# A change to a kernel

A Trainium2 kernel in raw Bass. Each change is traced through the code before it is run; then its result is given, and at the end why.

## The inputs

From the reference program:

~~~python
kernel_name = 'mk_adaln_ffn_d1_seqx_r2_a35757'
_drawn_inputs = setup_inputs
def setup_inputs(seed: int=0):
    np.random.seed(seed)
    _w = jnp.asarray
    def _rec_inputs():
        import jax
        import jax.numpy as jnp
        _rk = jax.random.key(seed)
        x = 0.5 + 0.2887 * jax.random.normal(jax.random.fold_in(_rk, 1), (8, 1024, 512), jnp.float32)
        _lenS = 1024 - jax.random.randint(jax.random.fold_in(_rk, 7), (8,), 0, max(1, 1024 // 4) + 1, jnp.int32)
        _lenS2 = 1024 - jax.random.randint(jax.random.fold_in(_rk, 8), (8,), 0, max(1, 1024 // 4) + 1, jnp.int32)
        condB_zX = jax.random.uniform(jax.random.fold_in(_rk, 11), (8,), jnp.float32, 0.0, 0.983423)
        condB_zY = jax.random.uniform(jax.random.fold_in(_rk, 12), (8,), jnp.float32, 0.0, 0.979075)
        condB_zR = jax.random.uniform(jax.random.fold_in(_rk, 13), (8,), jnp.float32, 0.0, 0.9968)
        return (x, condB_zX, condB_zY, condB_zR)
    x, condB_zX, condB_zY, condB_zR = _rec_inputs()
    def _L0_cond_setup():
        import jax, jax.numpy as jnp
        import numpy as np
        key = jax.random.key(seed)
        k1, k2, k3, k4 = jax.random.split(key, 4)
        B, H, W = (64, 512, 512)
        return {'y': jax.random.uniform(k1, (B, H, W), dtype=jnp.float32), 'zX': jax.random.uniform(k2, (B, 1), dtype=jnp.float32), 'zY': jax.random.uniform(k3, (B, 1), dtype=jnp.float32), 'zR': jax.random.uniform(k4, (B, 1), dtype=jnp.float32), 'dx': 1, 'dy': 1}
    _L0_cond_all = _L0_cond_setup()
    _L0_cond_in = {k: v for k, v in _L0_cond_all.items() if k in ()}
    del _L0_cond_all
    def _L0_ffn_setup():
        import jax, jax.numpy as jnp
        import numpy as np
        LORA_DIM = 16
        LORA_TOKEN_INDEX = 1
        B, S, D, H = (4, 1024, 512, 2048)
        key = jax.random.key(seed)
        ks = jax.random.split(key, 6)
        x = jax.random.normal(ks[0], (B, S, D), dtype=jnp.float32)
        W1 = jax.random.normal(ks[1], (H, D), dtype=jnp.float32) * 0.02
        b1 = jnp.zeros((H,), dtype=jnp.float32)
        W2 = jax.random.normal(ks[2], (D, H), dtype=jnp.float32) * 0.02
        b2 = jnp.zeros((D,), dtype=jnp.float32)
        scale = jnp.asarray(0.001, dtype=jnp.float32)
        return {'x': x, 'W1': W1, 'b1': b1, 'W2': W2, 'b2': b2, 'scale': scale}
    _L0_ffn_all = _L0_ffn_setup()
    _L0_ffn_in = {k: v for k, v in _L0_ffn_all.items() if k in ('W1', 'b1', 'W2', 'b2', 'scale')}
    del _L0_ffn_all
    return {'x': x, 'condB_zX': condB_zX, 'condB_zY': condB_zY, 'condB_zR': condB_zR, 'L0_ffn_W1': _L0_ffn_in['W1'], 'L0_ffn_b1': _L0_ffn_in['b1'], 'L0_ffn_W2': _L0_ffn_in['W2'], 'L0_ffn_b2': _L0_ffn_in['b2'], 'L0_ffn_scale': _L0_ffn_in['scale']}
def setup_inputs(seed=0):
    import zlib
    import numpy as np
    out = dict(_drawn_inputs(seed))
    spreads = {'L0_ffn_b1': (0.0, 0.1), 'L0_ffn_b2': (0.0, 0.1)}
    factors = {'condB_zR': 3.461}
    for name, (base, spread) in spreads.items():
        noise = np.random.default_rng([zlib.crc32(name.encode()), seed]).standard_normal(out[name].shape)
        drawn = base * np.exp(spread * noise) if base else spread * noise
        out[name] = jnp.asarray(drawn.astype(out[name].dtype))
    for name, factor in factors.items():
        out[name] = (out[name] * factor).astype(out[name].dtype)
    return out
~~~

## The kernel

This version passes the check below. Parts that the changes do not touch are left out, as marked.

~~~python
import concourse.bass as bass
from concourse import mybir
from contextlib import ExitStack
def adaln_ffn_kernel(nc: bass.Bass, xT, x, z, w1, b1, w2, b2, scale, out):
    f32 = mybir.dt.float32
    f32r = mybir.dt.float32r
    ALU = mybir.AluOpType
    ACT = mybir.ActivationFunctionType
    B, S, D = 8, 1024, 512
    NK, NI = 16, 8
    SP, DP = S + 2, D + 2
    EP = nc.dram_tensor("ep_scratch", (B * 8, D), f32, kind="Internal").ap()
    UV = nc.dram_tensor("uv_scratch", (NI, 2, 128, 512), f32, kind="Internal").ap()
    TD = nc.dram_tensor("td_scratch", (NI, 128, 512), f32, kind="Internal").ap()
    ctx = ExitStack()
    with ctx:
        def sb(name, shape, dt=f32):
# ... lines 18 to 29 stand in the diff
        W1l = sb("W1l", [128, 2, 5, 256], f32r)
        y12 = [sb("y1", [128, 4, 512]), sb("y2", [128, 4, 512])]
        SS = sb("SS", [128, 2, 512])
        X = sb("X", [128, 6, 130])
        R1 = sb("R1", [128, 2, 4, 256])
        Ts = sb("Ts", [128, 4, 256])
        UVs = sb("UVs", [128, 4, 512])
        W2s = sb("W2s", [128, 2, 512])
        xr = sb("xr", [128, 4, 512])
        EB1 = sb("EB1", [128, 256])
        EB2 = sb("EB2", [128, 4, 128])
        XS = sb("XS", [128, 6, 18])
        SC = sb("SC", [128, 2, 4, 8])
        b1t = sb("b1t", [128, NK])
        scr = sb("scr", [128, 4, 8])
        wz = sb("wz", [128, 256], mybir.dt.bfloat16)
        junk = sb("junk", [128, 1])
        zt = sb("zt", [128, B, 3])
        zc = sb("zc", [128, 2, B])
        zn = sb("zn", [64, 6])
        po = [ctx.enter_context(nc.psum_tensor(f"po{t}", [128, 512], f32)) for t in range(4)]
        ph = [ctx.enter_context(nc.psum_tensor(f"ph{t}", [128, 512], f32)) for t in range(4)]
        y1, y2 = y12
        N = xr[0:64, 0:3, :]
# ... lines 54 to 59 left out
        class Engine:
            def __init__(self, name):
                self.sem, self.plan = sem(name), []
            def put(self, when, emit, *after):
                mark = Mark(self.sem)
                self.plan.append((when, len(self.plan), emit, after, mark))
                return mark
            def settle(self):
                self.plan.sort(key=lambda q: q[:2])
                n = 0
                for _, _, emit, _, mark in self.plan:
# ... lines 71 to 73 left out
            def run(self, e):
                seen = {}
                for _, _, emit, after, mark in self.plan:
                    for m in after:
                        if isinstance(m, tuple):
                            m = m[0][m[1]]
                        if m is not None and seen.get(m.sem.name, 0) < m.value:
                            e.wait_ge(m.sem, m.value)
                            seen[m.sem.name] = m.value
                    ins = emit(e)
                    if mark.sem is self.sem:
                        ins.then_inc(self.sem, 1)
        class Slot:
            def __init__(self, name):
                self.sem, self.count = sem(name), 0
            def dma(self, eng, when, pairs, *after, **kw):
                self.count += 16 * len(pairs)
                mark = Mark(self.sem, self.count)
                def emit(e):
                    for dst, src in pairs:
                        e.dma_start(dst, src, **kw).then_inc(self.sem, 16)
                eng.plan.append((when, len(eng.plan), emit, after, mark))
                return mark
# ... lines 97 to 103 stand in the diff
        d_us = [Slot("d_us"), Slot("d_vs")]
        d_uv = [Slot(f"d_uv{i}") for i in range(4)]
        d_w = [Slot(f"d_w{i}") for i in range(2)]
        d_xr, d_xa = Slot("d_xr"), Slot("d_xa")
# ... lines 108 to 114 stand in the diff
            return lambda t: bass.AP(t.tensor, d0, list(dims))
        class Marks(dict):
            def at(self, b, *rest):
                return (self, (b, *rest)) if 0 <= b < B else None
        loE, loL, l2E, l2L = Marks(), Marks(), Marks(), Marks()
        hiE, hiL = Marks(), Marks()
        p1, p2, p6, p5, p3, p7, p4 = Marks(), Marks(), Marks(), Marks(), Marks(), Marks(), Marks()
        c11, c22, c21, cpP, cpU, cpV = Marks(), Marks(), Marks(), Marks(), Marks(), Marks()
        stU, stV, ldU, ldV = Marks(), Marks(), Marks(), Marks()
        loB, loT, loQ, tops, stT, ldQ, outer = Marks(), Marks(), Marks(), Marks(), Marks(), Marks(), Marks()
        w2lo, w2hi, w2fold = Marks(), Marks(), Marks()
        ev, stO, ldX = Marks(), Marks(), Marks()
        ytile = Marks()
        ymul, yadd, sten = Marks(), Marks(), Marks()
# ... lines 129 to 157 stand in the diff
        dve.put(us(6.0), lambda e: e.tensor_tensor(nB[:, 1:511], N[:, 1, 0:510], N[:, 1, 2:512], ALU.add), k_N)
        dve.put(us(6.1), lambda e: e.tensor_scalar(nB[:, 0:1], N[:, 1, 1:2], 2.0, None, ALU.mult))
        m = dve.put(us(6.2), lambda e: e.tensor_scalar(nB[:, 511:512], N[:, 1, 510:511], 2.0, None, ALU.mult))
        m2 = dve.put(us(6.3), lambda e: e.tensor_tensor(nW, nW, N[:, 1, :], ALU.mult), m_nw)
        m = dve.put(us(6.4), lambda e: e.scalar_tensor_tensor(nW, nB, zn[:, 0:1], nW, ALU.mult, ALU.add), m2)
        m = dve.put(us(6.5), lambda e: e.scalar_tensor_tensor(nW, nA, zn[:, 1:2], nW, ALU.mult, ALU.add), m, m_na)
# ... lines 164 to 172 stand in the diff
            o, tb = SC[:, b % 2, :, :], scr[:, :, :]
            a = dve.put(when, lambda e: e.tensor_scalar(o, cen, zc[:, 0, b:b + 1], zc[:, 1, b:b + 1],
                                                        ALU.mult, ALU.add), k, m_zc,
                        w2fold.at(b - 2, 15), outer.at(b - 2, 7))
            c = dve.put(when + .1, lambda e: e.tensor_tensor(tb, XS[:, 0:4, 2:17:2], XS[:, 2:6, 2:17:2], ALU.add))
            a = dve.put(when + .2, lambda e: e.tensor_tensor(o, o, cen, ALU.mult), a)
            a = dve.put(when + .3, lambda e: e.scalar_tensor_tensor(o, tb, zt[:, b, 0:1], o, ALU.mult, ALU.add), a)
# ... lines 180 to 239 stand in the diff
            yh, yl, s = (yh0, yl0, slot) if slot < 5 else (yh1, yl1, slot - 5)
            a = act.put(when, lambda e: e.activation(yh[:, s, :, cut], src[:, :, cut], ACT.Copy), free, *after)
            opd[b, slot] = dve.put(when + 5, lambda e: e.tensor_tensor(
                yl[:, s, :, cut], src[:, :, cut], yh[:, s, :, cut].bitcast(f32), ALU.subtract), a)
# ... lines 244 to 255 stand in the diff
                parts(b, w[4] + late, 2, S1, p5.at(b - 1, 7), m1, cut=cut)
                m2 = dve.put(w[5] + late, lambda e, cut=cut: e.tensor_tensor(A11[:, :, cut], A11[:, :, cut], S1[:, :, cut],
                                                                    ALU.subtract), opd.at(b, 0), m1, ytile.at(b, 3), ytile.at(b, 2))
                parts(b, w[6] + late, 3, A11, p6.at(b - 1, 7), m2, cut=cut)
                m4 = dve.put(w[7] + late, lambda e, cut=cut: e.tensor_tensor(A12[:, :, cut], A12[:, :, cut], A11[:, :, cut],
                                                                    ALU.add), opd.at(b, 1), m2)
                parts(b, w[8] + late, 4, A12, p3.at(b - 1, 7), m4, cut=cut)
            addS[b, "S2"] = m2
            addS[b, "S3"] = dve.put(w[3], lambda e: e.scalar_tensor_tensor(A21, A11, -1.0, A22, ALU.mult, ALU.subtract),
                                    m2)
            addS[b, "S4"] = m4
        def operands2(b):
            T = t0(b, 0, 0)
            parts(b, T + 20 if b else T + 20, 5, A21, p7.at(b - 1, 7), addS.at(b, "S3"))
            parts(b, T + 38 if b else T + 38, 6, A22, p4.at(b - 1, 7), ytile.at(b, 7))
# ... lines 271 to 279 stand in the diff
                             256 * (i % 2):256 * (i % 2) + 256].broadcast_to([128, 256]))], k_ep,
# ... lines 281 to 294 stand in the diff
                    R1[:, f, 2 * h:2 * h + 2, 128 * c:128 * c + 128], even.rearrange("p (a q) -> p a q", a=2),
                    ACT.Copy, scale=SC[:, b % 2, cd, j:j + 1]), k, scal.at(b), *free)
            outer[b, i] = m
            k = d_r[f].dma(pool, w[2], [(R1[:, f, :, :].rearrange("p a q -> p (a q)"), w1[i])], m, accum_op=ALU.add)
            past = (b, i - 1) if i else (b - 1, 7)
            m = pool.put(w[3], lambda e: e.tensor_tensor(
                Ts[:, 0:4:2, :], R1[:, f, 0:1, :].broadcast_to([128, 2, 256]), R1[:, f, 1:3, :], ALU.subtract),
                k, stT.at(*past), loT.at(*past), m_ep)
            m = pool.put(w[4], lambda e: e.tensor_tensor(Ts[:, 1, :], Ts[:, 0, :], R1[:, f, 2, :], ALU.subtract), m)
            tops[b, i] = m = pool.put(w[5], lambda e: e.tensor_tensor(Ts[:, 3, :], Ts[:, 1, :], R1[:, f, 3, :],
                                                                        ALU.add), m)
            stT[b, i] = d_ts.dma(sp, w[6], [(TD[i].rearrange("p (a q) -> p a q", a=2), Ts[:, 2:4, :])], m,
                                 ldQ.at(b - 1, i))
            free = p3.at(b, i - 2) if i > 1 else p4.at(b - 1, 0 if i == 0 else 7)
            a = act.put(w[7], lambda e: e.activation(W1h[:, f, 0:3, :], R1[:, f, 1:4, :], ACT.Copy), k, free)
            loB[b, i] = dve.put(w[8], lambda e: e.tensor_tensor(
                W1l[:, f, 0:3, :], R1[:, f, 1:4, :], W1h[:, f, 0:3, :].bitcast(f32), ALU.subtract), a)
            a = act.put(w[9], lambda e: e.activation(W1h[:, f, 3:5, :], Ts[:, 0:2, :], ACT.Copy), m, free)
            loT[b, i] = dve.put(w[10], lambda e: e.tensor_tensor(
                W1l[:, f, 3:5, :], Ts[:, 0:2, :], W1h[:, f, 3:5, :].bitcast(f32), ALU.subtract), a)
        def blk1(i):
            return (0, 0) if i == 0 else (1, 0 if i % 2 else 2)
        def w1_second(b, i):
            T, s = t0(b, 1, i), i % 2
            f, o = blk1(i)
            stage = R1[:, 1, 2 * s:2 * s + 2, :]
            free = [loB.at(b, 7), loT.at(b, 7)] if i < 2 else [loQ.at(b, i - 2)]
            k = ldQ[b, i] = d_t[s].dma(sp, T - 62, [(stage, TD[i].rearrange("p (a q) -> p a q", a=2))], stT.at(b, i), *free)
            a = act.put(T - 34, lambda e: e.activation(W1h[:, f, o:o + 2, :], stage, ACT.Copy), k,
                        p3.at(b, 6) if i == 0 else p3.at(b, 7) if i < 3 else p4.at(b, i - 2))
# ... lines 325 to 352 stand in the diff
                for c in range(2):
                    wc = slice(128 * c, 128 * c + 128)
                    e.matmul(bank[:, :], W1h[:, f, blk, wc], yh[:, s, c, :], start=first and c == 0, stop=False,
                             skip_group_check=not first)
                    e.matmul(bank[:, :], W1h[:, f, blk, wc], yl[:, s, c, :], start=False, stop=False,
                             skip_group_check=not first)
                    mm = e.matmul(bank[:, :], W1l[:, f, blk, wc], yh[:, s, c, :], start=False, stop=c == 1,
                                  skip_group_check=not first)
                return mm
            return pe.put(when, emit, *after)
        def layer2(when, b, h, i, late, tt):
            k = 2 * i + (1 if late == h else 0)
            k = 2 * i + 1 if (late, h) in ((0, 0), (1, 1)) else 2 * i
            def emit(e):
                for t in tt:
                    st = slice(128 * t, 128 * t + 128)
                    first, last = i == 0 and late == 0, i == NI - 1 and late == 1
                    e.matmul(po[t][:, :], gh[:, late, st], W2h[:, k, :], start=first, stop=False)
                    e.matmul(po[t][:, :], gh[:, late, st], W2l[:, k, :], start=False, stop=False)
                    mm = e.matmul(po[t][:, :], gl[:, late, st], W2h[:, k, :], start=False, stop=last)
                return mm
            after = [(loL if late else loE).at(b, h, i), w2lo.at(b, k ^ 1)]
            if i == 0 and late == 0:
                bb, hh = (b, 0) if h else (b - 1, 1)
                after += [ev.at(bb, hh, t) for t in tt]
            return pe.put(when, emit, *after)
        def gelu(b, h, i, late, bank, when, *after):
            k = 2 * i + 1 if (late, h) in ((0, 0), (1, 1)) else 2 * i
            m = act.put(when[0], lambda e: e.activation(bank[:, :], bank[:, :], ACT.Gelu, bias=b1t[:, k:k + 1]),
                        k_b1, *after)
            past = (b, h, i - 1) if i else (b, 0, 7) if h else (b - 1, 1, 7)
            a = act.put(when[1], lambda e: e.activation(gh[:, late, :], bank[:, :], ACT.Copy), m,
                        (l2L if late else l2E).at(*past))
            (loL if late else loE)[b, h, i] = dve.put(when[2], lambda e: e.tensor_tensor(
                gl[:, late, :], bank[:, :], gh[:, late, :].bitcast(f32), ALU.subtract), a)
        def half0(b, i):
            T, f = t0(b, 0, i), i % 2
            X, Y = ph[f], ph[2 + f]
            g = (b - 1, 1, i + 4)
            fx = [loE.at(b, 0, i - 2), loL.at(b, 0, i - 2)] if i > 1 else \
                [loL.at(b - 1, 1, 4 + i), loE.at(b - 1, 1, 6 + i)]
# ... lines 394 to 416 stand in the diff
            su, sv = ((1, 0), (2, 3))[i % 2]
            Z, Q = ph[i % 4], ph[(i + 2) % 4]
            f, o = blk1(i)
            free = c21.at(b, i - 2) if i > 1 else (stU.at(b, 7), stV.at(b, 7))[i]
            ldU[b, i] = d_uv[su].dma(sp, T - (26 if i else 14), [(UVs[:, su, :], UV[i, 0])], stU.at(b, i), free)
            free = c22.at(b, i - 2) if i > 1 else (c11.at(b, 7), c22.at(b - 1, 7))[i]
            ldV[b, i] = d_uv[sv].dma(sp, T - 30, [(UVs[:, sv, :], UV[i, 1])], stV.at(b, i), free)
            fz = [loE.at(b, 0, i + 4), loL.at(b, 0, i + 6)] if i < 2 else [loE.at(b, 0, i + 4), loE.at(b, 1, i - 2)] if i < 4 \
                else [loL.at(b, 1, i - 4), loE.at(b, 1, i - 2)]
            m = p7[b, i] = product(T, Z, f, o, yh1, yl1, 0, True, loQ.at(b, i), opd.at(b, 5), *fz)
            c22[b, i] = dve.put(T + 6, lambda e: e.tensor_tensor(Q[:, :], Z[:, :], UVs[:, sv, :], ALU.add),
                                m, ldV.at(b, i), loE.at(b, 0, i + 6) if i < 2 else loL.at(b, 1, i - 2))
            m = p4[b, i] = product(T + 18, Z, f, o + 1, yh1, yl1, 1, False, loQ.at(b, i), opd.at(b, 6), c22.at(b, i))
            c21[b, i] = dve.put(T + 24, lambda e: e.tensor_tensor(Z[:, :], Z[:, :], UVs[:, su, :], ALU.add),
                                m, ldU.at(b, i))
            gelu(b, 1, i, 0, Q, (T + 11, T + 18.5, T + 23), c22.at(b, i))
            gelu(b, 1, i, 1, Z, (T + 29, T + 36.5, T + 41), c21.at(b, i))
        def l2_of(b, h, i, T, h_next):
            spots = (12, 21, 24, 27) if h_next == 0 else (6, 9, 12, 15)
            for t in range(4):
                l2E[b, h, i] = layer2(T + spots[t], b, h, i, 0, [t])
            w = T + (36 if h_next == 0 else 24)
            if i < NI - 1:
                l2L[b, h, i] = layer2(w, b, h, i, 1, [0, 1, 2, 3])
            else:
                for t in range(4):
                    l2L[b, h, i] = m = layer2(w + 3 * t, b, h, i, 1, [t])
                    ev[b, h, t] = dve.put(w + 3 * t + 3, lambda e, t=t: e.tensor_tensor(
                        xr[:, t, :], po[t][:, :], xr[:, t, :], ALU.add), m, ldX.at(b, h))
# ... lines 446 to 452 stand in the diff
                         k_ep, *[stO.at(bb, hh, t) for t in range(4)],
                         addS.at(b, "S2") if h == 0 else addS.at(b + 1, "S2"),
# ... lines 455 to 465 stand in the diff
            past = (b - 1, 1, 7)
            load_x(b, 0)
            for i in range(NI):
                w1_pair(b, i)
                for n in range(2 * i, 2 * i + 2):
                    w2_tile(b, n)
                half0(b, i)
                if past[0] >= 0:
                    l2_of(*past, t0(b, 0, i), 0)
                past = (b, 0, i)
            if b + 1 < B:
                scalars(b + 1, t0(b, 1, 0) - 20)
                for n in range(8):
                    stencil(b + 1, n)
            for i in range(NI):
                w1_second(b, i)
            if b + 1 < B:
                operands(b + 1)
            load_x(b, 1)
            for i in range(NI):
                half1(b, i)
                l2_of(*past, t0(b, 1, i), 1)
                past = (b, 1, i)
        l2_of(*past, t0(B, 0, 0), 1)
        for q in (pe, act, dve, pool, sp):
            q.settle()
        block = ctx.enter_context(nc.Block())
        @block.sync
        def _(e):
            sp.run(e)
# ... lines 496 to 498 left out
        def _(e):
            pool.run(e)
        @block.tensor
        def _(e):
            pe.run(e)
        @block.scalar
        def _(e):
            act.run(e)
        @block.vector
        def _(e):
            dve.run(e)
_INS = ["xT", "x", "z", "w1", "b1", "w2", "b2", "scale"]
def kernel(x, condB_zX, condB_zY, condB_zR, L0_ffn_W1, L0_ffn_b1, L0_ffn_W2, L0_ffn_b2, L0_ffn_scale):
# ... lines 512 to 518 left out
    w2 = _np.asarray(L0_ffn_W2).reshape(512, 4, 128, 4).transpose(1, 3, 2, 0).reshape(16, 128, 512)
    xT = _np.pad(x.transpose(0, 2, 1), ((0, 0), (1, 1), (1, 1)), mode="reflect")
    data = {
        "xT": xT, "x": x, "z": _np.stack([condB_zX, condB_zY, condB_zR], axis=1),
        "w1": w1, "b1": L0_ffn_b1, "w2": w2, "b2": L0_ffn_b2, "scale": _np.asarray(L0_ffn_scale).reshape(1),
# ... lines 524 to 534 left out
~~~

## The check

Each version is built for the chip and then run in the instruction-level simulator with its race detector on. The run must end, and the outputs must be finite and agree with the reference within bounds. A version can fail by a data race, a semaphore race, a deadlock, NaN or inf, wrong values, a read of memory that it has not written, or a refusal by the build. The simulator fills memory that was never written with NaN and refuses most reads of bytes that still belong to an earlier tile.

## Change 1, to the kernel above

~~~diff
--- before.py
+++ after.py
@@ -18,12 +18,16 @@
             return ctx.enter_context(nc.sbuf_tensor(name, shape, dt))
         def sem(name):
             return ctx.enter_context(nc.semaphore(name))
+        with ExitStack() as early:
+            x0 = early.enter_context(nc.sbuf_tensor("x0", [128, 8, 1024], f32))
+            s0 = early.enter_context(nc.sbuf_tensor("s0", [128, 4, 2, 512], f32))
+            DG = early.enter_context(nc.sbuf_tensor("DG", [128, 4, 128], f32))
+        W2l = sb("W2l", [128, NK, 512], f32r)
+        W2h = sb("W2h", [128, NK, 512], f32r)
         yh0 = sb("yh0", [128, 5, 2, 512], f32r)
         yl0 = sb("yl0", [128, 5, 2, 512], f32r)
         yh1 = sb("yh1", [128, 2, 2, 512], f32r)
         yl1 = sb("yl1", [128, 2, 2, 512], f32r)
-        W2h = sb("W2h", [128, NK, 512], f32r)
-        W2l = sb("W2l", [128, NK, 512], f32r)
         gh = sb("gh", [128, 2, 512], f32r)
         gl = sb("gl", [128, 2, 512], f32r)
         W1h = sb("W1h", [128, 2, 5, 256], f32r)
@@ -97,7 +101,7 @@
         pe, act, dve, pool, sp = [Engine(n) for n in ("s_pe", "s_act", "s_dve", "s_pool", "s_sp")]
         d_z, d_zn, d_N, d_b1, d_ep = [Slot(n) for n in ("d_z", "d_zn", "d_N", "d_b1", "d_ep")]
         d_xs, d_e1, d_e2 = Slot("d_xs"), Slot("d_e1"), Slot("d_e2")
-        d_x = [Slot(f"d_x{i}") for i in range(5)]
+        d_x = [Slot(f"d_x{i}") for i in range(9)]
         d_r = [Slot(f"d_r{i}") for i in range(2)]
         d_t = [Slot(f"d_t{i}") for i in range(2)]
         d_ts = Slot("d_ts")
@@ -108,7 +112,7 @@
         d_o = [Slot(f"d_o{t}") for t in range(4)]
         U = 0.2267
         def us(a):
-            return (a - 36) / U
+            return (a - 31.6) / U
         def t0(b, h, i):
             return 720 * b + (432 + 36 * i if h else 54 * i)
         def sub(d0, *dims):
@@ -129,29 +133,29 @@
         opd = Marks()
         addS = Marks()
         scal = Marks()
-        k_z = d_z.dma(sp, us(1.0), [(zt[:, :, :].rearrange("p b i -> p (b i)"),
+        k_z = d_z.dma(sp, us(0.0), [(zt[:, :, :].rearrange("p b i -> p (b i)"),
                                      bass.AP(z.tensor, 0, [[0, 128], [1, 24]]))])
-        k_N = d_N.dma(sp, us(0.0), [(N, bass.AP(x.tensor, 0, [[S * D, 8], [2 * D, 8], [D, 3], [1, D]]))])
-        k_zn = d_zn.dma(sp, us(1.1), [(zn[:, 0:3], bass.AP(z.tensor, 0, [[3, 8], [0, 8], [1, 3]])),
+        k_N = d_N.dma(sp, us(0.3), [(N, bass.AP(x.tensor, 0, [[S * D, 8], [2 * D, 8], [D, 3], [1, D]]))])
+        k_zn = d_zn.dma(sp, us(0.1), [(zn[:, 0:3], bass.AP(z.tensor, 0, [[3, 8], [0, 8], [1, 3]])),
                                       (zn[:, 5:6], bass.AP(scale.tensor, 0, [[0, 64], [1, 1]]))])
         k_b1 = d_b1.dma(sp, us(9.0), [(b1t[:, :].rearrange("p (j c) -> p j c", j=4),
                                        b1.rearrange("(j p c) -> p j c", j=4, c=4))])
         m_wz = pool.put(us(0.0), lambda e: e.memset(wz[:, :], 0.0))
-        m = pool.put(us(0.1), lambda e: e.memset(EB2[0:64, 2, :], 0.0))
-        m_sel = pool.put(us(0.2), lambda e: e.memset(EB2[0:1, 2, :], 1.0), m)
-        diagonal = lambda a, v: lambda e: e.affine_select(EB2[:, a, :], v.broadcast_to([128, 128]), [[-1, 128]],
+        m = pool.put(us(0.1), lambda e: e.memset(DG[0:64, 2, :], 0.0))
+        m_sel = pool.put(us(0.2), lambda e: e.memset(DG[0:1, 2, :], 1.0), m)
+        diagonal = lambda a, v: lambda e: e.affine_select(DG[:, a, :], v.broadcast_to([128, 128]), [[-1, 128]],
                                                           ALU.is_equal, 0.0, base=0, channel_multiplier=1)
-        pool.put(us(5), diagonal(0, zt[:, 0, 0:1]), k_z)
-        pool.put(us(5.5), diagonal(1, zt[:, 0, 1:2]))
+        pool.put(us(2.6), diagonal(0, zt[:, 0, 0:1]), k_z)
+        pool.put(us(2.7), diagonal(1, zt[:, 0, 1:2]))
         act.put(us(2.0), lambda e: e.activation(junk[:, :], zt[:, 0, 0:1], ACT.Gelu), k_z)
         def coefficients(when, zz, first):
             a = dve.put(when, lambda e: e.tensor_scalar(zz[3], zz[2], -1.0, None, ALU.mult), first)
             a = dve.put(when + 0.1, lambda e: e.tensor_tensor(zz[4], zz[0], zz[1], ALU.add))
             a = dve.put(when + 0.2, lambda e: e.tensor_scalar(zz[4], zz[4], -2.0, None, ALU.mult), a)
             return dve.put(when + 0.3, lambda e: e.tensor_tensor(zz[4], zz[4], zz[2], ALU.add), a)
-        m_zn = coefficients(us(5.4), [zn[:, i:i + 1] for i in range(5)], k_zn)
-        m_zc = coefficients(us(5.2), [zt[:, :, 0], zt[:, :, 1], zt[:, :, 2], zc[:, 0, :], zc[:, 1, :]], k_z)
-        m_dg = pool.put(us(6.5), diagonal(3, zc[:, 1, 0:1]), m_zc)
+        m_zn = coefficients(us(4.4), [zn[:, i:i + 1] for i in range(5)], k_zn)
+        m_zc = coefficients(us(3), [zt[:, :, 0], zt[:, :, 1], zt[:, :, 2], zc[:, 0, :], zc[:, 1, :]], k_z)
+        m_dg = pool.put(us(4), diagonal(3, zc[:, 1, 0:1]), m_zc)
         m_nw = act.put(us(6.0), lambda e: e.activation(nW, N[:, 1, :], ACT.Identity, bias=zn[:, 4:5],
                                                        scale=zn[:, 3:4]), k_N, m_zn)
         m_na = pool.put(us(6.0), lambda e: e.tensor_tensor(nA, N[:, 0, :], N[:, 2, :], ALU.add), k_N)
@@ -164,9 +168,9 @@
         m_ep = dve.put(us(6.6), lambda e: e.tensor_scalar(
             N[:, 0, :].rearrange("p (c q) -> p c q", c=4), nW.rearrange("p (q c) -> p c q", c=4),
             zn[:, 5:6], None, ALU.mult), m)
-        k_ep = d_ep.dma(sp, us(13.0), [(EP[:, :], N[:, 0, :])], m_ep)
+        k_ep = d_ep.dma(sp, us(11.0), [(EP[:, :], N[:, 0, :])], m_ep)
         def scalars(b, when):
-            k = d_xs.dma(sp, when - 80 if b else us(1.3),
+            k = d_xs.dma(sp, when - 80 if b else us(1.4),
                          [(XS[:, :, :], bass.AP(xT.tensor, b * DP * SP + 1, [[4 * SP, 128], [SP, 6], [1, 18]]))],
                          scal.at(b - 1))
             cen = XS[:, 1:5, 2:17:2]
@@ -180,60 +184,58 @@
             c = dve.put(when + .4, lambda e: e.tensor_tensor(tb, XS[:, 1:5, 1:16:2], XS[:, 1:5, 3:18:2], ALU.add), a)
             scal[b,] = dve.put(when + .5, lambda e: e.scalar_tensor_tensor(o, tb, zt[:, b, 1:2], o,
                                                                           ALU.mult, ALU.add), c)
-        halo = lambda a: a.rearrange("p a q -> p (a q)")[:, 0:780].rearrange("p (r s) -> p r s", r=6)
-        Xs = [X[:, :, :], halo(UVs[:, 0:2, :]), halo(UVs[:, 2:4, :]), halo(R1[:, 1, :, :]), halo(SS[:, :, :])]
-        def stencil_pe(n, s, y_, w, free_x):
-            x_, bank = Xs[s], (po[0], po[1], po[2], None, po[3], ph[1], ph[3])[n]
-            kx = d_x[s].dma(act if n < 4 else sp, w[0], [(x_, bass.AP(
-                xT.tensor, 128 * n, [[4 * SP, 128], [SP, 6], [1, 130]]))], *free_x)
-            def emit(e):
-                near = [x_[:, 0:4, 1:129], x_[:, 2:6, 1:129], x_[:, 1:5, 0:128], x_[:, 1:5, 2:130], x_[:, 1:5, 1:129]]
-                for a, src in enumerate(near):
-                    mm = e.matmul(bank[:, :].rearrange("p (c s) -> p c s", c=4), EB2[:, (0, 0, 1, 1, 3)[a], :], src,
-                                  start=a == 0, stop=a == 4)
-                return mm
-            sten[0, n] = pe.put(w[7], emit, kx, m_dg)
-            ymul[0, n] = a = act.put(w[3], lambda e: e.activation(y_, x_[:, 1:5, 1:129], ACT.Square), kx)
-            ytile[0, n] = dve.put(w[5], lambda e: e.scalar_tensor_tensor(
-                y_, y_, zc[:, 0, 0:1], bank[:, :].rearrange("p (c s) -> p c s", c=4), ALU.mult, ALU.add),
-                a, m_zc, sten.at(0, n))
+        Xs = [x0[:, n, 0:780].rearrange("p (r s) -> p r s", r=6) for n in range(8)] + [X[:, :, :]]
+        four = lambda a: a.rearrange("p (c s) -> p c s", c=4)
         def stencil(b, n):
             h, q = divmod(n, 4)
             y_ = y12[h][:, :, 128 * q:128 * q + 128]
-            four = lambda a: a.rearrange("p (c s) -> p c s", c=4)
-            if b:
-                T = t0(b - 1, 0, 0) + 30 + 51 * n
-                s, pair = 0, SS
-                w = [T + a for a in (-4, 19, 29, 37, 43, 47, 51)]
+            if b == 0:
+                s, pair = n, s0[:, n // 4 * 2 + n % 2, :, :]
+                load = us((0.3, 0.5, 0.4, 0.6, 1.6, 1.7, 1.8, 1.5)[n])
+                adds = us((0, 0, 8, 10.7, 0, 0, 17, 13.4)[n])
+                adds = (adds, adds + 6)
+                mul, fin = us((5.5, 9, 7, 8, 11, 12.8, 20, 12)[n]), us((13, 18.3, 13.8, 14.4, 22.8, 27, 29.8, 20.6)[n])
+                fin = (fin, fin + 0.5, fin + 1)
+                free_x, free_y, prev = [], [], None
+            else:
+                s, pair = 8, SS
+                if b > 1 and n < 2:
+                    T = t0(b - 2, 1, 4 + 2 * n)
+                    load, adds, mul, fin = T - 42, (T - 6, T + 1), T + 24, (T + 29, T + 65, T + 69)
+                else:
+                    T = t0(b - 1, 0, n - 2 if b > 1 else n)
+                    load, adds, mul, fin = T - 7, (T + 25, T + 30), T + 38.5, (T + 43, T + 47, T + 51)
                 free_y = [addS.at(b - 1, "S3"), opd.at(b - 1, 1), opd.at(b - 1, 4)] if h == 0 \
                     else [opd.at(b - 1, 5), opd.at(b - 1, 6)]
                 past = (b, n - 1) if n else (b - 1, 7)
-                prev = ytile.at(*past)
-                free_x = [ymul.at(*past), yadd.at(*past), ymul.at(0, 4), sten.at(0, 4)]
-            else:
-                s, pair = (0, 1, 2, 3, 0, 1, 2, 4)[n], W2s
-                on_pe = n % 4 != 3
-                T = us((14.5, 17, 20.5, 18.5, 24, 27.5, 31, 29)[n])
-                w = [us((0.3, 0.5, 0.7, 0.9, 14.8, 18.4, 22, 1.1)[n]), us(9 if n == 3 else 20), us(10.5 if n == 3 else 21.5),
-                     us((8, 9, 10, 11.5, 19.5, 23.5, 27, 13)[n]), T, T + 3, T + 7, us(10 + 3.5 * (n - n // 4))]
-                free_y = []
-                prev = ytile.at(0, 3) if n == 7 else None
-                free_x = [ymul.at(0, n - 4), sten.at(0, n - 4)] if 3 < n < 7 else []
-                if b == 0 and on_pe:
-                    stencil_pe(n, s, y_, w, free_x)
-                    return
+                prev, free_x = (None, []) if past[0] == 0 else (ytile.at(*past), [ymul.at(*past), yadd.at(*past)])
             x_, st, sd = Xs[s], four(pair[:, 0, :]), four(pair[:, 1, :])
-            kx = d_x[s].dma(act if b == 0 and n < 4 else sp, w[0], [(x_, bass.AP(xT.tensor, b * DP * SP + 128 * n,
-                                                    [[4 * SP, 128], [SP, 6], [1, 130]]))], *free_x)
-            md = pool.put(w[1], lambda e: e.tensor_tensor(sd, x_[:, 0:4, 1:129], x_[:, 2:6, 1:129], ALU.add), kx, prev)
-            yadd[b, n] = mt = pool.put(w[2], lambda e: e.tensor_tensor(st, x_[:, 1:5, 0:128], x_[:, 1:5, 2:130],
-                                                                       ALU.add))
-            a = act.put(w[3], lambda e: e.activation(y_, x_[:, 1:5, 1:129], ACT.Identity, bias=zc[:, 1, b:b + 1],
-                                                     scale=zc[:, 0, b:b + 1]), kx, m_zc, *free_y)
-            ymul[b, n] = a = dve.put(w[4], lambda e: e.tensor_tensor(y_, y_, x_[:, 1:5, 1:129], ALU.mult), a)
-            a = dve.put(w[5], lambda e: e.scalar_tensor_tensor(y_, sd, zt[:, b, 0:1], y_, ALU.mult, ALU.add), a, md)
-            ytile[b, n] = dve.put(w[6], lambda e: e.scalar_tensor_tensor(y_, st, zt[:, b, 1:2], y_,
-                                                                         ALU.mult, ALU.add), a, mt)
+            mid, up, down, left, right = [x_[:, r:r + 4, c:c + 128] for r, c in ((1, 1), (0, 1), (2, 1), (1, 0), (1, 2))]
+            kx = d_x[s].dma(act if b == 0 and n < 3 else sp, load, [(x_, bass.AP(
+                xT.tensor, b * DP * SP + 128 * n, [[4 * SP, 128], [SP, 6], [1, 130]]))], *free_x)
+            by_pool = b > 0 or n in (2, 3, 6, 7)
+            if by_pool:
+                md = pool.put(adds[0], lambda e: e.tensor_tensor(sd, up, down, ALU.add), kx, prev)
+                yadd[b, n] = mt = pool.put(adds[1], lambda e: e.tensor_tensor(st, left, right, ALU.add))
+            if b == 0 and n not in (3, 7):
+                bank = (po[0], po[1], po[2], None, po[3], ph[1], ph[3])[n]
+                terms = [(3, mid), (0, sd), (1, st)] if by_pool else [(0, up), (0, down), (1, left), (1, right), (3, mid)]
+                def products(e):
+                    for a, (d, src) in enumerate(terms):
+                        mm = e.matmul(four(bank[:, :]), DG[:, d, :], src, start=a == 0, stop=a == len(terms) - 1)
+                    return mm
+                sten[0, n] = pe.put(us((5, 13.3, 9.6, 0, 17.8, 22.3, 26.8)[n]), products, kx, m_dg,
+                                    mt if by_pool else None)
+                ymul[0, n] = a = act.put(mul, lambda e: e.activation(y_, mid, ACT.Square), kx)
+                ytile[0, n] = dve.put(fin[0], lambda e: e.scalar_tensor_tensor(
+                    y_, y_, zc[:, 0, 0:1], four(bank[:, :]), ALU.mult, ALU.add), a, m_zc, sten.at(0, n))
+                return
+            a = act.put(mul, lambda e: e.activation(y_, mid, ACT.Identity, bias=zc[:, 1, b:b + 1],
+                                                    scale=zc[:, 0, b:b + 1]), kx, m_zc, *free_y)
+            ymul[b, n] = a = dve.put(fin[0], lambda e: e.tensor_tensor(y_, y_, mid, ALU.mult), a)
+            a = dve.put(fin[1], lambda e: e.scalar_tensor_tensor(y_, sd, zt[:, b, 0:1], y_, ALU.mult, ALU.add), a, md)
+            ytile[b, n] = dve.put(fin[2], lambda e: e.scalar_tensor_tensor(y_, st, zt[:, b, 1:2], y_,
+                                                                           ALU.mult, ALU.add), a, mt)
         A11, A12, A21, A22 = y1[:, 0:2, :], y1[:, 2:4, :], y2[:, 0:2, :], y2[:, 2:4, :]
         S1 = xr[:, 0:2, :]
         def parts(b, when, slot, src, free, *after, cut=slice(0, 512)):
@@ -244,12 +246,12 @@
         def operands(b):
             T = t0(b - 1, 1, 0)
             w = [T + a for a in (-30, 4, 56, 150, 82, 92, 100, 128, 134)] if b else \
-                [us(a) for a in (22, 23.2, 28.6, 38, 30.4, 29.3, 29.4, 30.8, 31)]
+                [us(a) for a in (18.9, 19.8, 27.7, 37, 29.6, 28.4, 28.5, 29.9, 30.1)]
             parts(b, w[0], 0, A11, p1.at(b - 1, 7), ytile.at(b, 3), ytile.at(b, 2))
             parts(b, w[1], 1, A12, p2.at(b - 1, 7), ytile.at(b, 3), ytile.at(b, 2))
             for q in range(1 if b else 2):
                 cut = slice(0, 512) if b else slice(256 * q, 256 * q + 256)
-                late = us(31.9) - us(28.6) if q else 0
+                late = us(30.7) - us(27.7) if q else 0
                 hi = [ytile.at(b, 7), ytile.at(b, 6)] if b or q else [ytile.at(b, 4), ytile.at(b, 5)]
                 m1 = dve.put(w[2] + late, lambda e, cut=cut: e.tensor_tensor(S1[:, :, cut], A21[:, :, cut], A22[:, :, cut], ALU.add),
                              *hi, *([m_ep, k_ep] if b == 0 else []), *[stO.at(b - 1, 0, t) for t in range(2)])
@@ -271,9 +273,9 @@
         def w1_pair(b, i):
             T, f, j = t0(b, 0, i), i % 2, i // 2
             ahead = (-134, -110, -100) if i == 1 else \
-                (-150, -118, -108) if i == 2 else (-162, -120, -110)
-            w = [T + a for a in (*ahead, -50, -43, -39, -30, -45, -36, -29.5, -21)] if b or i else \
-                [us(a) for a in (13.5, 14, 15.8, 22, 23.4, 24.2, 25, 22, 23.5, 25, 26)]
+                (-150, -118, -108) if i == 2 else (-162, -118, -108)
+            w = [T + a for a in (*ahead, -50, -43, -39, -30, -45, -36, -28, -21)] if b or i else \
+                [us(a) for a in (12.6, 13.4, 15.5, 22, 23.4, 24.2, 25, 21.5, 22.9, 25.5, 26.5)]
             back = outer.at(b, i - 1) if i else outer.at(b - 1, 7)
             if b or i:
                 k = d_e1.dma(sp, w[0], [(EB1[:, :], EP[8 * b + j:8 * b + j + 1,
@@ -281,14 +283,12 @@
                              None if (b, i) == (0, 1) else back)
                 even = EB1[:, :]
             else:
-                k = pe.put(w[0], lambda e: e.matmul(ph[2][:, 0:256], EB2[0:64, 2, :], N[:, 0, 0:256],
+                k = pe.put(w[0], lambda e: e.matmul(ph[2][:, 0:256], DG[0:64, 2, :], N[:, 0, 0:256],
                                                     start=True, stop=True), m_ep, m_sel)
                 even = ph[2][:, 0:256]
             free = [loT.at(b, i - 2), tops.at(b, i - 2)] if i > 1 else \
                 [tops.at(b - 1, 6), loT.at(b - 1, 6)] if i == 0 else [loQ.at(b - 1, 6), loQ.at(b - 1, 7)]
             free += [loB.at(b, i - 2)] if i > 1 else [loB.at(b - 1, 6)] if i == 0 else []
-            if b == 0 and i < 2:
-                free += [] if i == 0 else [ymul.at(0, 3), yadd.at(0, 3)]
             for cd in range(4):
                 h, c = divmod(cd, 2)
                 m = act.put(w[1] + 1.7 * cd, lambda e, h=h, c=c, cd=cd: e.activation(
@@ -325,28 +325,31 @@
             loQ[b, i] = dve.put(T - 29, lambda e: e.tensor_tensor(
                 W1l[:, f, o:o + 2, :], stage, W1h[:, f, o:o + 2, :].bitcast(f32), ALU.subtract), a)
         def w2_when(b, n):
-            return t0(b - 1, 1, 0) + 180 + 35 * n if b else 54 * (n // 2) + (6 if n % 2 == 0 else 34)
+            if b and n < 4:
+                T = t0(b - 1, 1, 4 + n)
+                return T + 13, T + 21.2, T + 28
+            T = t0(b, 0, (n - 4 if b else n) // 2)
+            return (T + 28, T + 42, T + 47) if n % 2 else (T + 12.5, T + 22.5, T + 27)
         k_e2 = {}
         def w2_tile(b, n):
-            k, when, s = n ^ 1, w2_when(b, n), n % 2
+            k, (when, w_hi, w_lo), s = n ^ 1, w2_when(b, n), n % 2
             jk, ck = divmod(k, 4)
             past = (b, n - 1) if n else (b - 1, 15)
             if n % 4 == 0:
-                k_e2[b, jk] = d_e2.dma(sp, when - 26 if b or n else us(31.2), [(
+                k_e2[b, jk] = d_e2.dma(sp, when - 28, [(
                     EB2[:, :, :], bass.AP(EP.tensor, (8 * b + 4) * D + jk * 128, [[0, 128], [D, 4], [1, 128]]))],
-                    k_ep, w2fold.at(*past), *([sten.at(0, 6), outer.at(0, 0)] if b == 0 and n == 0 else []))
+                    k_ep, w2fold.at(*past))
             past2 = (b, n - 2) if n > 1 else (b - 1, 14 + n)
-            kd = d_w[s].dma(sp, when - 30 if b or n else us(31.3), [(W2s[:, s, :], w2[k])], w2lo.at(*past2),
-                            *([ytile.at(0, 7), ytile.at(0, 6)] if b == 0 and n < 2 else []))
+            kd = d_w[s].dma(sp, when - (31 if n % 2 else 38), [(W2s[:, s, :], w2[k])], w2lo.at(*past2))
             for a in range(4):
                 m = dve.put(when + 1.5 * a, lambda e, a=a: e.scalar_tensor_tensor(
                     W2s[:, s, 128 * a:128 * a + 128], EB2[:, a, :], SC[:, b % 2, ck, 4 + a:5 + a],
                     W2s[:, s, 128 * a:128 * a + 128], ALU.mult, ALU.add), kd, k_e2[b, jk], scal.at(b))
             w2fold[b, n] = m
             done = l2E if k % 2 == 0 else l2L
-            m = act.put(when + 13, lambda e: e.activation(W2h[:, k, :], W2s[:, s, :], ACT.Copy), m,
+            m = act.put(w_hi, lambda e: e.activation(W2h[:, k, :], W2s[:, s, :], ACT.Copy), m,
                         done.at(b - 1, 1, k // 2))
-            w2lo[b, n] = dve.put(when + 19, lambda e: e.tensor_tensor(
+            w2lo[b, n] = dve.put(w_lo, lambda e: e.tensor_tensor(
                 W2l[:, k, :], W2s[:, s, :], W2h[:, k, :].bitcast(f32), ALU.subtract), m)
         def product(when, bank, f, blk, yh, yl, s, first, *after):
             def emit(e):
@@ -394,23 +397,20 @@
             fy = [loE.at(b, 0, i - 2)] if i > 1 else [loL.at(b - 1, 1, 6 + i), loE.at(b - 1, 1, 4 + i)]
             m = p1[b, i] = product(T, X, f, 0, yh0, yl0, 0, True, loB.at(b, i), opd.at(b, 0), *fx)
             cpP[b, i] = act.put(T + 6, lambda e: e.activation(UVs[:, 0, :], X[:, :], ACT.Copy), m,
-                                c11.at(b, i - 1) if i else c22.at(b - 1, 6),
-                                *([ytile.at(0, 5), ytile.at(0, 6)] if b == 0 else []))
+                                c11.at(b, i - 1) if i else c22.at(b - 1, 6))
             m = p2[b, i] = product(T + 6, Y, f, 2, yh0, yl0, 1, True, loB.at(b, i), opd.at(b, 1), *fy)
             c11[b, i] = dve.put(T + 12, lambda e: e.tensor_tensor(Y[:, :], Y[:, :], UVs[:, 0, :], ALU.add),
                                 m, cpP.at(b, i))
             m = p6[b, i] = product(T + 15, X, f, 4, yh0, yl0, 3, False, loT.at(b, i), opd.at(b, 3), cpP.at(b, i))
             cpU[b, i] = act.put(T + 21, lambda e: e.activation(UVs[:, 1, :], X[:, :], ACT.Copy), m,
-                                stU.at(b, i - 1) if i else c21.at(b - 1, 6),
-                                *([ytile.at(0, 5), ytile.at(0, 6)] if b == 0 else []))
+                                stU.at(b, i - 1) if i else c21.at(b - 1, 6))
             stU[b, i] = d_us[0].dma(sp, T + 24, [(UV[i, 0], UVs[:, 1, :])], cpU.at(b, i), ldU.at(b - 1, i))
             m = p5[b, i] = product(T + 30, X, f, 3, yh0, yl0, 2, False, loT.at(b, i), opd.at(b, 2), cpU.at(b, i))
             cpV[b, i] = act.put(T + 36, lambda e: e.activation(UVs[:, 2, :], X[:, :], ACT.Copy), m,
-                                stV.at(b, i - 1) if i else c21.at(b - 1, 7),
-                                ytile.at(0, 6) if b == 0 else None)
+                                stV.at(b, i - 1) if i else c21.at(b - 1, 7))
             stV[b, i] = d_us[1].dma(sp, T + 39, [(UV[i, 1], UVs[:, 2, :])], cpV.at(b, i), ldV.at(b - 1, i))
             m = p3[b, i] = product(T + 48, X, f, 1, yh0, yl0, 4, False, loB.at(b, i), opd.at(b, 4), cpV.at(b, i))
-            gelu(b, 0, i, 0, Y, (T + 23, T + 30.5, T + 37), c11.at(b, i))
+            gelu(b, 0, i, 0, Y, (T + 24, T + 30.5, T + 37), c11.at(b, i))
             gelu(b, 0, i, 1, X, (T + 55, T + 58, T + 64), p3.at(b, i))
         def half1(b, i):
             T = t0(b, 1, i)
@@ -446,7 +446,7 @@
                     stO[b, h, t] = d_o[t].dma(sp, w + 3 * t + 6, [(
                         out[b, 512 * h + 128 * t:512 * h + 128 * t + 128, :], xr[:, t, :])], ev.at(b, h, t))
         def load_x(b, h):
-            when = t0(b, 1, 5) if h else t0(b, 0, 2)
+            when = t0(b, 1, 5) if h else t0(b, 0, 5) + 20
             bb, hh = (b, 0) if h else (b - 1, 1)
             k = d_xr.dma(sp, when, [(xr[:, :, :], bass.AP(x.tensor, (b * S + 512 * h) * D,
                                                          [[D, 128], [128 * D, 4], [1, D]]))],
@@ -455,11 +455,11 @@
                          opd.at(b, 2) if h == 0 else opd.at(b + 1, 2))
             ldX[b, h] = d_xa.dma(pool, when + 62, [(xr[:, :, :], bass.AP(b2.tensor, 0, [[0, 128], [0, 4], [1, D]]))],
                                  k, accum_op=ALU.add)
-        scalars(0, us(13))
+        scalars(0, us(11.1))
         for n in range(8):
             stencil(0, n)
         pe.put(us(3), lambda e: [e.matmul(ph[0][:, 0:256], wz[:, 0:128], wz[:, :], start=True, stop=True)
-                                 for _ in range(36)][-1], m_wz)
+                                 for _ in range(20)][-1], m_wz)
         operands(0)
         for b in range(B):
             operands2(b)
~~~

### Trace

1. Hunks in order.
 - Allocation: `x0` (32 KiB per partition), `s0` (16 KiB) and `DG` (2 KiB) are allocated and released; `W2l` and `W2h` (32 KiB each) move into that place.
 - `d_x` grows from 5 to 9 slots, and `us()` has a new origin.
 - Prologue: diagonals move from `EB2` to `DG`, with new times.
 - Stencil rewritten: batch 0 uses `x0[:, n]`, `s0`, and banks `po[0..3]`, `ph[1]`, `ph[3]`; b ≥ 1 uses `X` and `SS`. All `fin` times are new.
 - `operands`: new batch-0 times, waits untouched.
 - `w1_pair`: times, `DG` selector, R1 waits dropped.
 - `w2_tile`: times, waits dropped.
 - `half0`: UVs waits dropped. `load_x`, `scalars(0)` and the warm-up count get new times or counts.

2. Space. The early three total 50 KiB and the two W2 buffers 64 KiB. If the released bytes are reused from the same start, the footprint does not grow. Then `x0[:, n]` lies on `W2l[2n]` and `W2l[2n+1]`, `s0[:, m]` on `W2h[2m]` and `W2h[2m+1]`, and `DG` on `W2h[8]`.

3. Can a W2 write overtake the prologue's reads? The first W2h write is ACT at 22.5 (n=0, k=1), after the DVE fold at 12.5. The last stencil op on DVE is `ytile(0,6)` at us(29.8) = -7.9, so every batch-0 `ytile` precedes the fold on DVE. The Trainium skill states that VectorE's queue is strict FIFO. Each `ytile` waits for its PE product or its Pool adds, so reads of `s0`, `DG` and `x0` by PE and Pool are behind it. ACT reads `x0` at us(20) at the latest, on the same queue as the W2h copy, and the W2l write waits for that copy. The `DG[0:64, 2, :]` matmul is waited on by the outer activations. This aliasing closes.

4. Are the diagonals written first? Pool writes `DG[0]` at us(2.6) after `k_z`, `DG[1]` at 2.7, and `DG[3]` at 4 after `m_zc`. The products wait for `m_dg`, a later count on Pool's semaphore. The selector row waits for `m_sel`. All are covered.

5. Prologue deadlock? PE's n=2 product sits at us(9.6) and waits for a Pool add at us(8)+6 units, which is us(9.36). The Pool adds for n=2, 3, 7 need only `kx`; sp and act issue those loads with no preceding wait (`free_x = []`, `prev = None`). Pool never waits on PE here. No cycle.

6. Correction of the unit: `adds = (adds, adds + 6)` and `fin + 0.5` add schedule units, not us. Six units are 1.36 us, and `fin + 1` is 0.23 us. The step 5 conclusion stands.

7. DVE order of the batch-0 `ytile` marks, from `fin`:
 - n=0 at 13
 - n=2 at 13.8
 - n=3 from 14.4 to 14.63
 - n=1 at 18.3
 - n=7 from 20.6
 - n=4 at 22.8
 - n=5 at 27
 - n=6 at 29.8
 In the old code n=1 ended at us(17)+3 units = 17.7, n=3 at about 20.1 and n=2 at about 21.2, so n=2 and n=3 were the last of the first half. Now n=1 is the last.

8. Who depends on that order? `parts(b, w[0], 0, A11, p1.at(b - 1, 7), ytile.at(b, 3), ytile.at(b, 2))`, with the default `cut=slice(0, 512)`. `A11 = y1[:, 0:2, :]` takes all 512 columns, and tile n owns columns 128n to 128n+127 through `y12[h][:, :, 128 * q:128 * q + 128]`. The read thus includes columns 128:256, whose final value is `ytile[0, 1]`. Does a wait for `ytile(0,3)` and `ytile(0,2)` imply `ytile(0,1)`? Marks are values of one DVE semaphore in sorted plan order. Value(n=3) is reached at position 14.63 and n=1 at 18.3 comes later. It does not imply it.

9. Does something else order it? The reader is ACT at us(18.9): `act.put(when, ... e.activation(yh[:, s, :, cut], src[:, :, cut], ACT.Copy), free, *after)`. `p1.at(-1, 7)` is None. Earlier ACT work, beside the `junk` Gelu at us(2.0) behind `k_z` and the loads of n=0 to 2, is:
 - the `mul` activations up to us(12.8), which wait for `kx` and at most `m_zc`
 - `m_nw`, behind `m_zn`
 - the outer activations of `w1_pair(0, 0)` from us(13.4), which wait for the PE matmul at us(12.6), itself behind `m_ep`, and for `scal(0)` on DVE near us(11.1)
 None needs a DVE count as late as 18.3. The activations of `outer(0,1)` start at -56, just after us(18.9) = -56.02, and could not help.
 So ACT can read columns 128:256 while DVE's `scalar_tensor_tensor(y_, y_, zc[:, 0, 0:1], four(bank[:, :]), ...)` for n=1 is still to write them. `parts` slot 1 on A12 at us(19.8) carries the same two waits and the same exposure. The low part on DVE at `when + 5` is behind n=1 in the queue, so only the ACT read is exposed.

10. Second half of y: `hi` is `ytile(4)`, `ytile(5)` for columns 0:256 and `ytile(7)`, `ytile(6)` for the rest. DVE does the S1 addition itself, in order, and both pairs are named. Closed. S1 overwrites `N`, still read by the `DG` matmul at us(12.6) on PE; n=5's product at 22.3 follows it on PE, and `ytile(0,5)` is waited on. Closed.

11. b ≥ 2, n < 2 stencils. For b=2, n=0 the y1 write is at 600, with `addS(1,"S3")` at 582 and `opd(1,4)` at 571 named in `free_y`. n=1 reloads `X` at 606, waiting for `ymul(2,0)` (605) and `yadd(2,0)` (577). Pool at 642 waits for `ytile(2,0)` at 645; that chain needs Pool only up to 577, so no cycle is seen. In these batches n=0 to 3 finish in order, so waits on `ytile(3)` cover all four.

12. W2 staging. The n=2 load at 28.5 waits for `w2lo(0,0)` (27); n=3 at 51 waits for `w2lo(0,1)` (47). `EB2` reloads name the preceding `w2fold`. The dropped waits concerned W2s, UVs, R1 and EB2, and in the stencil X and SS, no longer used by the batch-0 stencil. PE's reuse of `ph[1]` and `ph[3]` at 54 waits for `loB(0,1)` on DVE at 18, past `ytile(0,5)` and `ytile(0,6)`. Closed.

13. Weighing. Aliasing, banks, staging and queue order close. One fault remains: tile n=1 moved behind n=3 on DVE while the ACT splits of A11 and A12 still wait only for tiles 2 and 3. That missing edge exists on every schedule, and the accesses are a DVE write and an ACT read of the same y1 bytes. The race detector should report it in the prologue, before wrong values could reach the output comparison. The forecast is a data race.

Verdict before the run: it fails with a data race (chance of passing: 5 in 100).

### Result

The version failed with a data race.

~~~text
RaceCondition: Single-core race (core 0)
READ(y1) without proper synchronization with prior op WRITE(y1) which is Activation instruction #9, but this READ is only synchronized with Activation instructions through #8.
Prior Instruction I-9181 : ACT Activation wait:S[d_x1]>=16 out=[dt.float32@y1_set+128:[[2048, 128], [512, 4], [1, 128]]] in=[dt.float32@x0_set+1155:[[8192, 128], [130, 4], [1, 128]], 0, 1, 0] func=ActivationFunctionType.Square  update:S[s_act]++1
Current Instruction I-9195 : ACT Activation wait:S[s_dve]>=26 out=[dt.float32r@yh0_set:[[5120, 128], [1, 1024]]] in=[dt.float32@y1_set:[[2048, 128], [1, 1024]], 0, 1, 0] func=ActivationFunctionType.Copy  update:S[s_act]++1
~~~

## Trying a fix

Steps 7 to 9 found this fault. I-9181 is the `Square` for n=1 (`d_x1`, `y1_set+128`); I-9195 is the slot 0 copy of A11. Its `s_dve>=26` is the count of `ytile(0,3)`; counting the printed DVE plan, `ytile(0,1)` is likely 27. Both A11 and A12 splits need that mark.

~~~diff
--- before.py
+++ after.py
@@ -248,6 +248,6 @@
             w = [T + a for a in (-30, 4, 56, 150, 82, 92, 100, 128, 134)] if b else \
                 [us(a) for a in (18.9, 19.8, 27.7, 37, 29.6, 28.4, 28.5, 29.9, 30.1)]
-            parts(b, w[0], 0, A11, p1.at(b - 1, 7), ytile.at(b, 3), ytile.at(b, 2))
-            parts(b, w[1], 1, A12, p2.at(b - 1, 7), ytile.at(b, 3), ytile.at(b, 2))
+            parts(b, w[0], 0, A11, p1.at(b - 1, 7), ytile.at(b, 3), ytile.at(b, 2), ytile.at(b, 1))
+            parts(b, w[1], 1, A12, p2.at(b - 1, 7), ytile.at(b, 3), ytile.at(b, 2), ytile.at(b, 1))
             for q in range(1 if b else 2):
                 cut = slice(0, 512) if b else slice(256 * q, 256 * q + 256)
~~~

The mark of n=1 is the last of the four first-half tiles in batch 0, and its DVE instruction waits for the `Square`, so one wait orders both writes before the ACT reads. The tile is planned at us(18.3) and needs no later ACT work, so no cycle arises. In later batches tile 1 precedes tile 3. The in-place A11 update already waits for `opd(0,0)`, planned after tile 1. A second fault in the left-out lines remains the main risk. Chance of passing: 85 in 100.

The patched version passed the check.

The run confirms that the wait for `ytile(0,1)` closes the reported race and that no second fault shows in this check; the patched version was not run on a chip. The patch cures the fault and keeps the new tile order. The two ACT splits now stay behind one more DVE mark in batch 0. The try says that both splits need the mark, but the A11 split comes first on ACT, and its wait also covers the A12 split behind it: `seen` then holds the count, so the changed A12 line emits no further wait. That line was not tested alone.

## Why change 1 failed

A wait on a DVE mark covers only what stands up to that mark in the DVE plan, and what that work had itself waited for, such as the `mul` activation of each tile. Before the change n=1 (`us(17)` + 3) came ahead of n=2 (`us(20.5)` + 3) and n=3 (`us(18.5)` + 7), so the two named tiles covered it.

That queue order on ACT does not count as synchronization here comes from the message; for the DVE write beside it, the Trainium skill says that engines synchronize only through semaphores. On a chip the final DVE write of n=1 is equally unordered against the Copy, so a half-finished tile can be read; no run on a chip shows it.

The trace in hindsight. The forecast was right. Steps 7 to 9 decided it. The last sentence of step 9 does not hold under this check: it takes the order of one queue as enough, while the message rejects an ACT read of a write that stands earlier on the same ACT queue. The slot-0 low part on DVE waits only for the Copy, so in the failing version it too lacked a wait that reaches `ytile(0,1)`; in the patched version the Copy carries that wait.

Steps 9 and 13 paired the read with the DVE write of n=1; the message names the earlier ACT write of that tile. One missing wait exposes both. The A12 read of step 9 is likely equally exposed, though the message does not name it.

Step 10 did not look at the A22 read in `operands2`, which names tile 7 alone although tile 6 ends last, as it did before the change; the slot-5 wait on `S3`, earlier on ACT, covers it. Step 2 rested on assumed reuse of released bytes. The patched version keeps the aliasing and the dropped waits of steps 2, 3 and 12, and passes.

To carry over. When a change reorders producers on one queue, recheck each consumer that waits only for the formerly last ones: list every tile its access covers, and confirm that each one is reached by a wait of the consumer or by an earlier wait on the consumer's queue.
